# A change to a kernel

A Trainium2 kernel in raw Bass. Each change is traced through the code before it is run; then its result is given, and at the end why.

## The inputs

From the reference program:

~~~python
kernel_name = 'mk_xattn_ffn_d4_seqx_r8_612d60'
~~~

The reference program's inputs, by name, type and shape:

~~~text
x: float32 [8, 128, 128]
ctx_1024: float32 [8, 128, 128]
L0_xattn_wq_w: float32 [128, 128]
L0_xattn_wq_b: float32 [128]
L0_xattn_wk_w: float32 [128, 128]
L0_xattn_wk_b: float32 [128]
L0_xattn_wv_w: float32 [128, 128]
L0_xattn_wv_b: float32 [128]
L0_xattn_wo_w: float32 [128, 128]
L0_xattn_wo_b: float32 [128]
L0_ffn_Wg: float32 [128, 8]
L0_ffn_gamma: float32 [8, 128]
L0_ffn_beta: float32 [8, 128]
L0_ffn_W1: float32 [8, 128, 512]
L0_ffn_b1: float32 [8, 512]
L0_ffn_W2: float32 [8, 512, 128]
L0_ffn_b2: float32 [8, 128]
L1_xattn_Wk: float32 [128, 128]
L1_xattn_bk: float32 [128]
L1_xattn_Wv: float32 [128, 128]
L1_xattn_bv: float32 [128]
L1_xattn_Wq: float32 [16, 128, 128]
L1_xattn_bq: float32 [16, 128]
L1_xattn_Wo: float32 [2048, 128]
L1_xattn_bo: float32 [128]
L1_xattn_Wg: float32 [128, 512]
L1_xattn_bg: float32 [512]
L1_xattn_Wl: float32 [128, 512]
L1_xattn_bl: float32 [512]
L1_xattn_Wm: float32 [512, 128]
L1_xattn_bm: float32 [128]
L1_xattn_g1: float32 [128]
L1_xattn_b1: float32 [128]
L1_xattn_g2: float32 [128]
L1_xattn_b2: float32 [128]
L1_ffn_Wg: float32 [128, 16]
L1_ffn_bg: float32 [16]
L1_ffn_bias: float32 [16]
L1_ffn_W1: float32 [16, 128, 256]
L1_ffn_b1: float32 [16, 256]
L1_ffn_W2: float32 [16, 256, 128]
L1_ffn_b2: float32 [16, 128]
L2_xattn_Wq: float32 [128, 128]
L2_xattn_bq: float32 [128]
L2_xattn_Wk: float32 [128, 128]
L2_xattn_bk: float32 [128]
L2_xattn_Wv: float32 [128, 128]
L2_xattn_bv: float32 [128]
L2_xattn_Wo: float32 [128, 128]
L2_xattn_bo: float32 [128]
L2_ffn_router_w: float32 [8, 128]
L2_ffn_w_gate: float32 [8, 128, 512]
L2_ffn_w_up: float32 [8, 128, 512]
L2_ffn_w_down: float32 [8, 512, 128]
L3_xattn_w_sim: float32 [384]
L3_xattn_b_sim: float32 [1]
L3_xattn_W_qv: float32 [512, 128]
L3_xattn_b_qv: float32 [128]
L3_ffn_router_w: float32 [8, 128]
L3_ffn_router_b: float32 [8]
L3_ffn_w1: float32 [8, 128, 512]
L3_ffn_b1: float32 [8, 512]
L3_ffn_w2: float32 [8, 512, 128]
L3_ffn_b2: float32 [8, 128]
L3_ffn_gamma: float32 [128]
L3_ffn_beta: float32 [128]
~~~

## The kernel

This version passes the check below. Parts that the changes do not touch are left out, as marked.

~~~python
import concourse.bass as bass
from concourse import mybir
from contextlib import ExitStack
NB, P, D = 8, 128, 128
T = NB * P
H = 16
DH = D // H
E0, F0 = 8, 512
E1, F1 = 16, 256
E2, F2 = 8, 512
F3 = 512
FM = 512
# ... lines 13 to 17 left out
    at = 0
# ... lines 19 to 22 left out
_place(COLS, [("bq0", 1), ("bk0", 1), ("gamma0", E0), ("beta0", E0 + 1), ("b1_0", E0 * F0 // P),
              ("bk1", 1), ("bq1", H), ("bg1", FM // P), ("bl1", FM // P), ("b1_1", E1 * F1 // P),
              ("bq2", 1), ("bk2", 1), ("w1s", 1), ("w2s", 1), ("w3s", 1), ("b1_3", F3 // P)])
_place(ROWS, [("bv0", D), ("bo0", D), ("bv1", D), ("bo1", D), ("bm1", D), ("g1", D), ("be1", D),
# ... lines 27 to 37 left out
def pipelined(eng, order, groups, iterations, close):
    for stage, n, back in stages(order, groups, True, False):
        stage(0, n)
    close()
    if iterations > 1:
        with eng.Fori(1, iterations) as it:
            for stage, n, back in stages(order, groups, True, True):
                stage(it - back, n)
            close()
    for stage, n, back in stages(order, groups, False, True):
        stage(iterations - 1, n)
    close()
class Steps:
    def __init__(self, eng, sem):
        self.eng, self.sem, self.n = eng, sem, 0
# ... lines 53 to 55 left out
    def close(self):
# ... lines 57 to 60 left out
def build(nc, x_in, ctx_in, ctxT_in, cols_in, rows_in, sq_in, w0_in, w1q_in, w1o_in, w1m_in, w1_in,
# ... lines 62 to 69 left out
    with ctx:
        def sb(name, shape, dt=F32):
            return ctx.enter_context(nc.sbuf_tensor(name, shape, dt))
        def sem(name):
            return ctx.enter_context(nc.semaphore(name))
# ... lines 75 to 80 left out
        iv = sb("values_ctx", [P, NB, D])
        mv = sb("values_state", [P, NB, D])
        xm = iv
# ... lines 84 to 91 left out
        scratch = sb("scratch", [P, 10, 512])
        hT_all = sb("hidden", [P, 2, 4, 512])
        def part(at, **sizes):
            return scratch[:, at:at + 2, :].rearrange("p a (h t) -> p a h t", **sizes)
# ... lines 96 to 105 left out
        qmk = part(2, t=P)
        mva = part(4, t=D)
        heads = part(6, t=D)
        y_wide = scratch[:, 8, :]
        hT = hT_all
        normed = scratch[:, 4:8, :].rearrange("p (s a) t -> p s (a t)", s=2)
# ... lines 112 to 117 left out
        cw_wide = scratch[:, 0:4, :].rearrange("p (s a) t -> p s (a t)", s=2)
# ... lines 119 to 133 left out
        def head_part(pair, h):
            return pair[h // 8][:, h % 8 * D:(h % 8 + 1) * D]
        def head_group(raw, k):
            return raw[:, 8 * k:8 * k + 8, :].rearrange("p h d -> p (h d)")
# ... lines 138 to 144 stand in the diff
        mean_var = sb("mean_var", [P, NB, 2])
        var_eps = sb("var_eps", [P, NB])
        rstd = sb("rstd", [P, NB])
        neg_max = sb("neg_max", [P, 8, 4])
        neg_max8 = neg_max[:, :, :].rearrange("p (n a) i -> p n (a i)", a=2)
        UNITS = 2 * NB
# ... lines 151 to 156 stand in the diff
        self_arg = sb("self_arg", [P, 2, 4])
        self_exp = sb("self_exp", [P, 2, 4])
        self_w = sb("self_weight", [P, 2, 4])
        ranked = sb("ranked", [P, P + 8])
# ... lines 161 to 180 left out
        def col(name, i=0, n=1):
            at = COLS[name][0] + i
            return cols[:, bass.ds(at, n)] if not isinstance(at, int) else cols[:, at:at + n]
# ... lines 184 to 198 left out
        bank = [banks[i // 2][:, i % 2, :] for i in range(8)]
# ... lines 200 to 217 left out
        dve_steps = sem("dve_steps")
# ... lines 219 to 248 left out
        keptT_done = sem("keptT_done")
        v_kept_ready = sem("v_kept_ready")
        y_attn_done = sem("y_attn_done")
# ... lines 252 to 257 stand in the diff
        wide_probsT_ready = sem("wide_probsT_ready")
        qmk_ready = sem("qmk_ready")
        self_w_ready = sem("self_w_ready")
        mva_ready = sem("mva_ready")
# ... lines 262 to 264 left out
        headsT_ready = sem("headsT_ready")
# ... lines 266 to 342 left out
        class FFN:
            def __init__(self, experts, width, gated, first, bias, up_bias):
                self.E, self.FC, self.gated = experts, width // P, gated
                self.first, self.bias, self.up_bias = first, bias, up_bias
# ... lines 347 to 367 left out
        class Experts(FFN):
            def __init__(self, experts, width, gated, first, bias, before, cw_rows):
                super().__init__(experts, width, gated, first, bias, None)
# ... lines 371 to 429 left out
        def halves(eng, order, f, close, between={}, before_last=None, after_first=None):
# ... lines 431 to 535 left out
        def _(pool):
            st = Steps(pool, pool_steps)
            pool.memset(ident[:, :], 0.0).then_inc(st.sem, st.one())
            pool.memset(head_mask[:, :], 1.0).then_inc(st.sem, st.one())
            pool.memset(neg_half[:, :], -0.5).then_inc(st.sem, st.one())
            pool.memset(ones[:, :], 1.0).then_inc(st.sem, st.one())
# ... lines 542 to 689 left out
            def mlp_rows():
                pool.wait_ge(rows_wanted, 1)
                pool.sem_inc(rows_wanted, -1)
                pool.tensor_tensor(mv[:, :, :], xm[:, :, :], row_b("bm1"), ALU.add).then_inc(rows_added, 1)
                pool.tensor_tensor(x[:, :, :], x[:, :, :], row_b("be2"), ALU.add).then_inc(rows_added, 1)
# ... lines 695 to 703 left out
            def wide_attention():
                def self_products(it, n):
                    if n % 16 == 0:
                        pool.wait_ge(keys_ready, 3 + n // 16)
                    pool.wait_ge(qh_ready, n + 1)
                    tok = slice(n // 16 * 512, n // 16 * 512 + 512)
                    pool.tensor_tensor(scratch[:, 2 + n % 2, :], scratch[:, n % 2, :], qT[:, tok], ALU.mult)\
# ... lines 711 to 719 left out
                def add_row(it, n):
                    four = slice(0, 4) if n == 9 else slice(4, 8)
                    pool.tensor_tensor(xn[:, four, :], xn[:, four, :],
                                       row("bo1")[:, None, :].broadcast_to([P, 4, D]), ALU.add)\
# ... lines 724 to 742 left out
                pipelined(pool, [(lambda it, n: inverse_roots((0,)), (15,), 12), (self_values, range(32), 4),
# ... lines 744 to 748 left out
                          32, 1, st.close)
# ... lines 750 to 761 left out
            pool.memset(scratch[:, 8:10, :], 0.0).then_inc(st.sem, st.one())
# ... lines 763 to 777 left out
        def _(act):
            st = Steps(act, act_steps)
            def evacuate_transposed(dst, also=(), split=False, at=0):
                for half in range(2):
# ... lines 782 to 784 left out
                    act.activation(dst[:, tokens], bank[at + half][:, :], ACT.Copy).then_inc(st.sem, st.one())
                    if split:
                        act.activation(in_hi[:, 0, tokens], bank[at + half][:, :], ACT.Copy)\
# ... lines 788 to 794 left out
                st.close()
            def enter_halves(f, begun=False):
                def take(half):
# ... lines 798 to 801 left out
                    act.activation(in_hi[:, 0, tokens], source, ACT.Copy).then_inc(st.sem, st.one())
                    act.activation(xnT[:, tokens], source, ACT.Copy).then_inc(st.sem, st.one())
# ... lines 804 to 809 left out
            def enter_narrow(prune):
                for half in range(2):
                    tokens = slice(half * 512, (half + 1) * 512)
                    act.wait_ge(keys_projected, 2 * prune + half + 1)
                    act.activation(in_hi[:, 0, tokens], bank[2 + half][:, :], ACT.Identity,
                                   bias=col("bk2" if prune else "bk0")).then_inc(keys_rounded, 1)
                for half in range(2):
# ... lines 817 to 819 left out
                    act.activation(xnT[:, tokens], bank[half][:, :], ACT.Copy).then_inc(feat_ready, 1)
            def narrow_attention(prune):
                def exps(it, n):
                    act.wait_ge(neg_max_ready[prune], n + 1)
                    for i in range(8):
                        h = 8 * (n % 2) + i
                        act.activation(prob[:, n // 2 % 2, h, :], b8(n % (2 if prune else 3))[:, i, :], ACT.Exp,
                                       bias=neg_max8[:, n % 4, i:i + 1],
                                       accum_out=z[:, n // 2 % 2, h:h + 1]).then_inc(exps_done[prune], 1)
                def copy_first(it, n):
                    act.wait_ge(first_turned[prune], n + 1)
                    h = 8 * (n % 2)
                    act.activation(probT_all[n // 4 % 2][:, n // 2 % 2, h:h + 4, :], b4(6), ACT.Copy)\
                        .then_inc(first_copied[prune], 1)
                if prune:
                    pipelined(act, [(exps, range(UNITS), 1), (copy_first, range(UNITS), 2)], UNITS, 1, st.close)
                else:
                    pipelined(act, [(exps, range(UNITS), 1)], UNITS, 1, st.close)
            def round_heads():
                act.wait_ge(w1_attn_loaded, 32)
                for raw, hi in ((wq1, wq_hi), (wo1, wo_hi)):
                    for k in range(2):
                        act.activation(hi[k], head_group(raw, k), ACT.Copy).then_inc(attn_rounded, 1)
            def evacuate_context_keys():
                for half in range(2):
                    act.wait_ge(projected_act, half + 1)
                    act.activation(kT[:, half * 512:(half + 1) * 512], bank[2 + half][:, :], ACT.Identity,
                                   bias=col("bk1")).then_inc(keys_ready, 1)
            def evacuate_state_keys(it, half):
                act.wait_ge(projected_act, half + 3)
                act.activation(qT[:, half * 512:(half + 1) * 512], bank[2 + half][:, :], ACT.Identity,
                               bias=col("bk1")).then_inc(keys_ready, 1)
            def take_tokens(it, half):
# ... lines 853 to 855 left out
                act.activation(xnT[:, tokens], bank[4 + half][:, :], ACT.Copy).then_inc(feat_ready, 1)
                act.activation(in_hi[:, 0, tokens], bank[4 + half][:, :], ACT.Copy)\
                    .then_inc(input_hi_ready, 1)
            def wide_attention():
                def copy_probsT(it, n):
                    act.wait_ge(wide_probsT_done, n + 1)
                    act.activation(probT[:, 0, 4 * (n % 2):4 * (n % 2) + 4, :], b4(3), ACT.Copy)\
                        .then_inc(wide_probsT_ready, 1)
# ... lines 864 to 869 stand in the diff
                def exps(it, n):
                    act.wait_ge(wide_max_ready, n + 1)
                    for i in range(4):
                        act.activation(prob[:, 0, 4 * (n % 2) + i, :], b4(1 + n % 2)[:, i, :],
                                       ACT.Exp, bias=neg_max[:, n % 8, i:i + 1], scale=SC1,
                                       accum_out=z[:, 0, 4 * (n % 2) + i:4 * (n % 2) + i + 1])\
                            .then_inc(wide_probs_ready, 1)
                    act.activation(self_exp[:, n % 2, :], self_arg[:, n % 2, :], ACT.Exp)\
                        .then_inc(wide_probs_ready, 1)
# ... lines 879 to 886 stand in the diff
                act.activation(gap_exp[:, :], gap[:, :], ACT.Exp).then_inc(gap_exp_ready, 1)
            def ffn(f, enter=True, begun=False):
                tokens_in = enter_halves(f, begun) if enter else None
                def hidden(i, n):
                    half, e = n % 2, 2 * i + n // 2
                    for fc in range(f.FC):
# ... lines 893 to 896 left out
                        kw = {"bias": col(f.bias, e * f.FC + fc)} if f.bias else {}
# ... lines 898 to 902 left out
                halves(act, order, f, st.close, {2: router_exp} if f.E > 1 else {})
            def mixed(f):
                tokens_in = enter_halves(f)
                def first_layer(s, fc):
# ... lines 907 to 910 left out
                    kw = {"bias": col(f.bias, e * f.FC + fc)} if f.bias else {}
                    act.activation(h_full[:, j, :], bank[f.hidden_bank(s, fc)][:, :], f.first, **kw)\
                        .then_inc(first_ready, 1)
                def high_part(s, fc):
                    j = f.slot(s, fc)
                    act.wait_ge(weighted_ready, f.weighted_count(s, fc))
                    if f.gated:
                        act.activation(h_hi[:, j, :], bank[f.up_bank(s, fc)][:, :], ACT.Copy).then_inc(hi_ready, 1)
# ... lines 919 to 925 left out
                def round_first(e):
# ... lines 927 to 930 left out
                    act.activation(w_hi[:, e % 2, n], w_in[:, n], ACT.Copy).then_inc(w1_rounded, 1)
                def round_second(e):
# ... lines 933 to 937 left out
                    act.activation(w2_hi[:, e % 2, n], w_out[:, e % 2, n], ACT.Copy).then_inc(w2_rounded, 1)
                def copy_weights():
                    for half in range(2):
                        act.wait_ge(cw_turned, f.at["turned"] + half + 1)
                        act.activation(cwT[0:f.E, half * 512:(half + 1) * 512],
                                       bank[f.turned[half]][0:f.E, :], ACT.Copy).then_inc(cw_rows_ready, 1)
# ... lines 944 to 976 left out
                for half in range(2):
                    act.wait_ge(outputs_done, f.outputs_count(f.steps - 2 + half))
                    act.activation(y_feat[:, 4 * half:4 * half + 4, :], b4(f.sums[half]), ACT.Copy)\
# ... lines 980 to 983 left out
            for dst, half, at, done in ((xnT, 0, 4, feat_ready), (kT, 0, 6, feat_ready_dve),
# ... lines 985 to 987 left out
                act.activation(dst[:, half * 512:(half + 1) * 512], bank[at][:, :], ACT.Copy).then_inc(done, 1)
# ... lines 989 to 991 left out
            take_tokens(0, 0)
            evacuate_state_keys(0, 0)
# ... lines 994 to 1001 left out
            for g in range(2):
                act.wait_ge(x3_neg, 1)
                act.sem_inc(x3_neg, -1)
                for i in range(4):
                    b = 4 * g + i
                    act.activation(prob[:, 0, b, :], b4(g)[:, i, :], ACT.Exp,
                                   bias=neg_max[:, g, i:i + 1], accum_out=z[:, 0, b:b + 1])\
# ... lines 1009 to 1013 left out
            act.activation(batt2[:, :], batt[:, :], ACT.Exp, bias=bstat[:, 0:1],
# ... lines 1015 to 1019 left out
        def _(pe):
            def mm(o, l, rh, start=True, stop=True, **kw):
                return pe.matmul(o, l, rh, start=start, stop=stop, **kw)
            def transpose_half(half, src, at):
                pe.wait_ge(norm_tok_ready, 1)
                pe.sem_inc(norm_tok_ready, -1)
                for i in range(4):
                    t = pe.transpose(b4(at)[:, i, :], src[:, 4 * half + i, :], ident[:, :])
# ... lines 1028 to 1031 left out
            def project(weight, src, at, halves=(0, 1), done=projected):
                for half in halves:
                    mm(bank[at + half][:, :], weight, src[:, half * 512:(half + 1) * 512])\
                        .then_inc(done, 1)
            def project_tok(weight, src, at, halves=(0, 1)):
                for b in range(4 * halves[0], 4 * halves[-1] + 4):
                    m = mm(b4(at + b // 4)[:, b % 4, :], src[:, b * P:(b + 1) * P], weight)
                    if b % 4 == 3:
                        m.then_inc(projected, 1)
            def split_products(o, left, right, start, stop):
                mm(o, left(LOW), right(HIGH), start=start, stop=False)
                mm(o, left(HIGH), right(LOW), start=False, stop=False)
                return mm(o, left(HIGH), right(HIGH), start=False, stop=stop)
            def attention_output(prune, weight, half, at):
                pe.wait_ge(out_copied[prune], (2 if prune else 4) * (half + 1))
                for i in range(4):
                    b = 4 * half + i
                    m = mm(b4(at)[:, i, :], attT[:, b * P:(b + 1) * P], weight)
                m.then_inc(y_attn_done, 1)
            def narrow_attention(prune):
# ... lines 1052 to 1054 left out
                def scores(it, n):
# ... lines 1056 to 1065 left out
                    for left, right in ((q_b_lo, k_mask_hi), (q_b_hi, k_mask_lo), (q_b_hi, k_mask_hi)):
                        for g in range(2):
                            p = slice(32 * (2 * (n % 2) + g), 32 * (2 * (n % 2) + g) + 32)
                            m = mm(banks[n % slots][:, g, :], left[p, at, :],
# ... lines 1070 to 1072 left out
                def turn(it, n):
# ... lines 1074 to 1078 left out
                    for part, done in ((0, first_turned), (1, second_turned)):
# ... lines 1080 to 1083 left out
                        for i in range(4):
                            t = pe.transpose(b4(6 + part)[:, i, :],
                                             prob[:, n // 2 % 2, 8 * (n % 2) + 4 * part + i, :], ident[:, :])
                        t.then_inc(done[prune], 1)
                def head_outputs(o, source, turned, at):
                    for i in range(4):
                        for j in range(4):
                            h = 4 * j + i
                            m = mm(o[32 * j:32 * j + 32, :], source[:, at, h, :], turned[:, at, h, :],
                                   start=(i == 0), stop=(i == 3))
                    return m
                def values(it, n):
# ... lines 1096 to 1099 left out
                    pe.transpose(bank[7][:, 256:256 + P],
                                 r_wide[:, n // 2 % 4, :, :].rearrange("p h d -> p (h d)"), ident[:, :])
                    head_outputs(bank[7][:, 0:P], v_wide, probT_all[0], at).then_inc(out_done[prune], 1)
                def column_sums(it, n):
# ... lines 1104 to 1108 left out
                    for i in range(8):
                        own = slice(32 * (i % 4), 32 * (i % 4) + 32)
                        m = mm(bank[4 + n // 4 % 2][own, 0:P], inverse_column(n, i),
# ... lines 1112 to 1114 left out
                def turn_kept(it, n):
                    pe.wait_ge(kept_ready, n // 4 + 1)
                    pe.transpose(bank[4 + n // 4 % 2][:, P:2 * P], kept[:, :], ident[:, :])\
                        .then_inc(keptT_done, 1)
                def values_kept(it, n):
# ... lines 1120 to 1124 left out
                    for at in range(2):
                        pe.transpose(out_bank[:, at * P:at * P + P],
                                     r_wide[:, n // 4 % 2 * 2 + at, :, :].rearrange("p h d -> p (h d)"), ident[:, :])
# ... lines 1128 to 1139 left out
                if prune:
                    pipelined(pe, [(scores, range(UNITS), 0), (rest_queries, (0,), 0),
                                   (turn_kept, last, 4), (turn, range(UNITS), 2),
# ... lines 1143 to 1145 left out
                else:
                    pipelined(pe, [(scores, range(UNITS), 0), (rest_queries, (0,), 0),
                                   (values, range(1, UNITS, 2), 3), (turn, range(UNITS), 2),
                                   (first_output, (0,), 17)], UNITS, 1, lambda: None)
            def wide_attention():
                def queries(it, n):
                    h, tokens = n % 16, slice(n // 16 * 512, n // 16 * 512 + 512)
                    if n % 16 == 0:
                        pe.wait_ge(input_ready, 1)
                        pe.sem_inc(input_ready, -1)
                    if n == 0:
                        pe.wait_ge(attn_split, 1)
                    elif n == 8:
                        pe.wait_ge(attn_split, 3)
                    split_products(bank[0][:, :], lambda part: head_part((wq_lo, wq_hi)[part], h),
                                   lambda part: (in_lo, in_hi)[part][:, 0, tokens], True, True)\
                        .then_inc(heads_q_done, 1)
                def turn_state(it, n):
                    transpose_half(1, xn, 5)
                def state_rest(it, n):
                    pe.wait_ge(feat_ready, 1)
                    pe.sem_inc(feat_ready, -1)
                    project(w("wk1"), xnT, 2, (1,), projected_act)
# ... lines 1169 to 1182 stand in the diff
                        b = n // 16 * 4 + i
                        mm(b4(1 + n % 2)[:, i, :], qh[:, n % 2, i, :], kT[:, b * P:(b + 1) * P])
                def turn(it, n):
                    pe.wait_ge(wide_probs_ready, 5 * (n + 1))
                    if n == 20:
                        pe.wait_ge(y_read, 1)
                    for i in range(4):
                        t = pe.transpose(b4(3)[:, i, :], prob[:, 0, 4 * (n % 2) + i, :], ident[:, :])
                    t.then_inc(wide_probsT_done, 1)
                def values(it, n):
                    if n == 0:
                        pe.wait_ge(state_values_ready, 2)
                    pe.wait_ge(wide_probsT_ready, n + 1)
                    for i in range(4):
                        m = mm(b4(4)[:, i, :], probT[:, 0, 4 * (n % 2) + i, :], iv[:, n // 16 * 4 + i, :])
# ... lines 1198 to 1203 stand in the diff
                def output(it, n):
                    h = n % 16
                    if n == 0:
                        pe.wait_ge(attn_split, 2)
# ... lines 1208 to 1211 left out
                    pe.wait_ge(headsT_ready, n + 1)
# ... lines 1213 to 1217 left out
                def turn_sums(it, n):
                    pe.wait_ge(y_copied, 1 + n // 16)
                    for i in range(4):
                        t = pe.transpose(b4(3)[:, i, :], y_wide[:, i * P:(i + 1) * P], ident[:, :])
                    t.then_inc(y_turned, 1)
# ... lines 1223 to 1232 stand in the diff
                m.then_inc(router_done, 1)
            def turn_weights(experts):
                pe.wait_ge(cw_ready, 1)
                pe.sem_inc(cw_ready, -1)
# ... lines 1237 to 1240 left out
                for b in range(NB):
                    t = pe.transpose(b4(4 + b // 4)[0:experts, b % 4, :], cw[:, b, 0:experts], ident[:, :])
                t.then_inc(cwT_done, 1)
            def bias_products(b2, experts):
# ... lines 1245 to 1249 left out
                for b in range(NB):
                    m = mm(b4(4 + b // 4)[:, b % 4, :], cwT[0:experts, b * P:(b + 1) * P], b2[0:experts, :])
                m.then_inc(bias_done, 1)
            def ffn(f, b2=None, source=None, router=None):
# ... lines 1254 to 1284 left out
                def output(i, n):
# ... lines 1286 to 1293 left out
                    for t in range(4):
                        tokens = slice(t * P, (t + 1) * P)
                        for fc in range(f.FC):
                            m = mm(b4(f.output_bank(n))[:, t, :], hT[:, half, fc, tokens], f.w2(sub, fc),
# ... lines 1298 to 1308 left out
                if f.gated:
                    hidden(0, 0)
                    transpose_half(1, source, f.entry_bank(1))
                    output(0, 0)
                    hidden(0, 1)
                    routing()
                    output(0, 1)
                    return
                if f.E == 1:
# ... lines 1318 to 1320 left out
                    output(0, 0)
                    hidden(0, 1)
                    routing()
                    output(0, 1)
                    return
                halves(pe, [(hidden, range(4), 0), (output, range(4), 1)], f, lambda: None, {0: routing},
# ... lines 1327 to 1331 left out
            def mixed(f, b2, source, router):
# ... lines 1333 to 1373 left out
                def turn_weights():
# ... lines 1375 to 1378 left out
                    for half in range(2):
                        if f.gated and half == 1:
                            pe.wait_ge(outputs_read, f.read_count(0))
                        for i in range(4):
                            t = pe.transpose(b4(f.turned[half])[0:f.E, i, :], cw[:, 4 * half + i, 0:f.E],
                                             ident[:, :])
                        t.then_inc(cw_turned, 1)
                def plain_output(s):
# ... lines 1387 to 1400 left out
                    for t in range(4):
                        for fc in range(f.FC):
                            m = mm(b4(f.plain_banks[s])[:, t, :], h_full[:, f.slot(s, fc), t * P:(t + 1) * P],
                                   f.w2(sub, fc), start=(fc == 0), stop=(fc == f.FC - 1))
                    m.then_inc(outputs_done, 1)
                def output(s):
# ... lines 1407 to 1513 left out
            pe.transpose(bank[3][0:NB, 0:P], m_sim[:, :], ident[:, :]).then_inc(x3_mT, 1)
# ... lines 1515 to 1532 left out
            pe.transpose(bank[3][:, 256:256 + NB], batt[:, :], ident[0:NB, 0:NB]).then_inc(x3_bT, 1)
# ... lines 1534 to 1545 left out
        def _(dve):
            st = Steps(dve, dve_steps)
            def norm_stats(half, src, eps):
# ... lines 1549 to 1557 left out
                dve.tensor_scalar(var_eps[:, four], mean_var[:, four, 1], eps, None, ALU.add)\
# ... lines 1559 to 1561 left out
            def norm_apply(half, src, dst, give=None, gamma=None, shift=None, meanwhile=None):
# ... lines 1563 to 1573 left out
                for b in batches:
                    if gamma:
                        dve.scalar_tensor_tensor(dst[:, b, :], src[:, b, :], rstd[:, b:b + 1], shift(b),
                                                 ALU.mult, ALU.add).then_inc(st.sem, st.one())
# ... lines 1578 to 1591 left out
            def add_row_to_x(name):
                dve.tensor_tensor(x[:, :, :], x[:, :, :], row_b(name), ALU.add).then_inc(st.sem, st.one())
# ... lines 1594 to 1596 left out
            def copy_queries(prune, half):
                dve.wait_ge(projected, 1)
                dve.sem_inc(projected, -1)
                dve.tensor_scalar(qT[:, half * 512:(half + 1) * 512], bank[6 + half][:, :],
                                  col("bq2" if prune else "bq0"), SC0, ALU.add, ALU.mult)\
                    .then_inc(queries_ready, 1)
            def split_keys(prune):
                for half in range(2):
                    tokens = slice(half * 512, (half + 1) * 512)
                    dve.wait_ge(keys_rounded, 2 * prune + half + 1)
                    dve.scalar_tensor_tensor(in_lo[:, 0, tokens], bank[2 + half][:, :],
                                             col("bk2" if prune else "bk0"), in_hi[:, 0, tokens],
                                             ALU.add, ALU.subtract).then_inc(keys_split, 1)
            def copy_values(dst, at, bias, done=None):
                for half in range(2):
                    dve.wait_ge(projected, 1)
                    dve.sem_inc(projected, -1)
                    token, count = (done, 1) if done else (st.sem, st.one())
                    dve.tensor_tensor(dst[:, 4 * half:4 * half + 4, :], b4(at + half),
                                      row(bias)[:, None, :].broadcast_to([P, 4, D]), ALU.add)\
                        .then_inc(token, count)
            def attention_output(half, at):
# ... lines 1619 to 1624 left out
                dve.tensor_tensor(part, part, b4(at), ALU.add).then_inc(st.sem, st.one())
                norm_stats(half, x, 1e-5)
            def narrow_attention(prune):
                def maxima(it, n):
# ... lines 1629 to 1651 left out
                def scale_out(it, n):
                    dve.wait_ge(out_done[prune], n // 2 + 1)
                    at = n // 2 % 2
                    dve.tensor_copy(out_copy[:, at, :], bank[7][:, 0:P]).then_inc(st.sem, st.one())
                    dve.wait_ge(st.sem, st.n)
                    dve.tensor_tensor(attT[:, n // 2 * P:n // 2 * P + P], out_copy[:, at, :],
                                      bank[7][:, 256:256 + P], ALU.mult).then_inc(out_copied[prune], 1)
                def scale_kept(it, n):
                    dve.wait_ge(out_done[prune], n // 4 + 1)
                    out_bank = bank[4 + n // 4 % 2]
                    both = out_copy[:, :, :].rearrange("p b t -> p (b t)")
# ... lines 1663 to 1704 left out
                st.close()
                last = range(3, UNITS, 4)
                if prune:
                    pipelined(dve, [(pad, (0,), 0), (inverse_sums, range(UNITS), 2), (maxima, range(UNITS), 0),
# ... lines 1709 to 1711 left out
                                    (rank_second, last, 3)], UNITS, 1, st.close)
                else:
                    pipelined(dve, [(inverse_sums, range(UNITS), 2), (maxima, range(UNITS), 0),
                                    (rest_queries, (0,), 0), (scale_out, range(1, UNITS, 2), 3),
                                    (copy_both, range(UNITS), 2), (first_output, (0,), 17)], UNITS, 1, st.close)
# ... lines 1717 to 1726 stand in the diff
                        dve.sem_inc(projected, -1)
                        dve.tensor_tensor(mv[:, 4 * half:4 * half + 4, :], b4(4 + half),
                                          row("bv1")[:, None, :].broadcast_to([P, 4, D]), ALU.add)\
                            .then_inc(state_values_ready, 1)
                def second_tokens(it, n):
                    split_input(1)
                def low_headsT(it, n):
                    dve.wait_ge(headsT_hi_ready, n + 1)
                    dve.tensor_tensor(headsT_lo[:, n % 2, :], bank[5][:, :], headsT_hi32[:, n % 2, :],
# ... lines 1736 to 1742 stand in the diff
                    dve.tensor_tensor(m, m, own, ALU.max).then_inc(st.sem, st.one())
                    dve.wait_ge(st.sem, st.n)
                    dve.tensor_scalar(neg_max[:, n % 8, :], m, -SC1, None, ALU.mult).then_inc(st.sem, st.one())
                    dve.wait_ge(st.sem, st.n)
                    dve.scalar_tensor_tensor(self_arg[:, n % 2, :], own, SC1, neg_max[:, n % 8, :],
                                             ALU.mult, ALU.add).then_inc(wide_max_ready, 1)
                def weights(it, n):
# ... lines 1750 to 1752 left out
                    dve.tensor_tensor(total, z[:, 0, four], self_exp[:, n % 2, :], ALU.add)\
# ... lines 1754 to 1759 left out
                def heads_out(it, n):
                    dve.wait_ge(mva_ready, n + 1)
                    dve.wait_ge(pv_done, n + 1)
                    for i in range(4):
                        dve.scalar_tensor_tensor(heads[:, n % 2, i, :], b4(4)[:, i, :],
                                                 r[:, 0, 4 * (n % 4) + i:4 * (n % 4) + i + 1],
                                                 mva[:, n % 2, i, :], ALU.mult, ALU.add)\
                            .then_inc(heads_ready, 1)
                def residual(it, n):
# ... lines 1769 to 1773 left out
                    dve.tensor_tensor(att[:, four, :], xn[:, four, :], b4(3), ALU.add).then_inc(y_read, 1)
# ... lines 1775 to 1780 left out
                def variance(it, n):
# ... lines 1782 to 1785 left out
                    dve.tensor_scalar(var_eps[:, 0:4], mean_var[:, 0:4, 1], 1e-6, None, ALU.add)\
# ... lines 1787 to 1792 left out
                def scale(it, b):
# ... lines 1794 to 1797 left out
                    for i in (b, b + 1):
                        dve.scalar_tensor_tensor(xm[:, i, :], att[:, i, :], rstd[:, i:i + 1], row("be1"),
                                                 ALU.mult, ALU.add).then_inc(st.sem, st.one())
                    if b == 2:
# ... lines 1802 to 1810 stand in the diff
            def route(experts, biases, give=(), at=7):
                dve.wait_ge(router_done, 1)
                dve.sem_inc(router_done, -1)
                lg = logits[:, :, 0:experts]
# ... lines 1815 to 1818 left out
                for bias in biases:
                    dve.wait_ge(st.sem, st.n)
                    dve.tensor_tensor(lg, lg, row(bias)[:, None, :].broadcast_to([P, NB, experts]), ALU.add)\
# ... lines 1822 to 1837 left out
                dve.tensor_scalar(w_a[:, :], gap_exp[:, :], 1.0, None, ALU.add).then_inc(st.sem, st.one())
# ... lines 1839 to 1854 left out
                dve.tensor_tensor(cw[:, :, 0:experts], cw[:, :, 0:experts], cw_b[:, :, 0:experts], ALU.add)\
# ... lines 1856 to 1868 left out
            def add_biases():
                dve.wait_ge(bias_done, 1)
                dve.sem_inc(bias_done, -1)
                for half in range(2):
                    part = x[:, 4 * half:4 * half + 4, :]
                    dve.tensor_tensor(part, part, b4(4 + half), ALU.add).then_inc(st.sem, st.one())
# ... lines 1875 to 1882 left out
            def scaled_input(e, sub, halves=(0, 1)):
                for half in halves:
                    tokens = slice(half * 512, (half + 1) * 512)
                    for part in (in_hi, normed):
                        dve.tensor_scalar(part[:, sub, tokens], kT[:, tokens], col("gamma0", e),
                                          col("beta0", e), ALU.mult, ALU.add).then_inc(st.sem, st.one())
# ... lines 1889 to 1891 left out
            def ffn(f, finish, between={}, before_last=None):
                def gate(half, fc):
# ... lines 1894 to 1896 left out
                    dve.scalar_tensor_tensor(h, up, col(f.up_bias, fc), h, ALU.add, ALU.mult)\
# ... lines 1898 to 1900 left out
                def output(i, n):
# ... lines 1902 to 1908 left out
                order = [(output, range(4), 1)]
                if f is ffn0:
                    order.insert(0, (next_input, (0, 2), 0))
                st.close()
                if f.gated:
# ... lines 1914 to 1917 left out
                    output(0, 0)
                    before_last(gate)
                    output(0, 1)
                    return
                halves(dve, order, f, st.close, between, before_last)
            def combine(e, n, ps):
                for t in range(4):
                    b = 4 * (n % 2) + t
                    dve.scalar_tensor_tensor(x[:, b, :], ps[:, t, :], cw[:, b, bass.ds(e, 1)],
                                             x[:, b, :], ALU.mult, ALU.add).then_inc(st.sem, st.one())
            def mixed(f, biases):
# ... lines 1929 to 1933 left out
                def weigh(s, fc):
# ... lines 1935 to 1940 left out
                    else:
# ... lines 1942 to 1945 left out
                        dve.scalar_tensor_tensor(h if fc == 0 else source, source, col(f.bias, e * f.FC + fc),
                                                 cw_wide[:, e % 2, half * 512:(half + 1) * 512],
                                                 ALU.add, ALU.mult).then_inc(weighted_ready, 1)
# ... lines 1949 to 1962 left out
                st.close()
# ... lines 1964 to 1987 left out
            def add_sums(half):
# ... lines 1989 to 1991 left out
                dve.tensor_tensor(x[:, f_half, :], x[:, f_half, :], b4(half), ALU.add)\
                    .then_inc(st.sem, st.one())
                dve.wait_ge(st.sem, st.n)
            def residual_into(dst):
                def finish(e, n, ps):
                    part = dst[:, 4 * n:4 * n + 4, :]
                    dve.tensor_tensor(part, part, ps, ALU.add).then_inc(st.sem, st.one())
# ... lines 1999 to 2007 left out
            copy_values(iv, 4, "bv0", values_copied)
# ... lines 2009 to 2021 left out
            def weights0():
                route(E0, [], give=[cw_ready])
                dve.tensor_tensor(cw_sum[:, :], w_a[:, :], w_b[:, :], ALU.add).then_inc(st.sem, st.one())
                dve.wait_ge(st.sem, st.n)
                for b in range(NB):
                    dve.scalar_tensor_tensor(x[:, b, :], xn[:, b, :], cw_sum[:, b:b + 1], x[:, b, :],
                                             ALU.mult, ALU.add).then_inc(st.sem, st.one())
# ... lines 2029 to 2033 left out
            dve.wait_ge(input_ready, 2)
            dve.sem_inc(input_ready, -2)
            norm_apply(0, x, xn, norm_tok_ready)
            norm_stats(1, x, 1e-5)
            split_input(0)
            norm_apply(1, x, xn, norm_tok_ready)
            copy_values(iv, 6, "bv1")
            wide_attention()
            mlp_norm(1)
            dve.sem_inc(rows_wanted, 1)
            def first_block_norm(gate):
                norm_stats(0, mv, 1e-6)
                gate(1, 0)
# ... lines 2047 to 2069 left out
            copy_values(iv, 4, "bv2", values_copied)
# ... lines 2071 to 2080 left out
            def add_features(banks):
                dve.wait_ge(st.sem, st.n)
                for half in range(2):
# ... lines 2084 to 2086 left out
                    dve.tensor_tensor(part, part, b4(banks + half), ALU.add).then_inc(st.sem, st.one())
# ... lines 2088 to 2092 left out
            dve.tensor_scalar(qT[:, :], xnT[:, :], col("w3s"), col("w2s"), ALU.mult, ALU.add)\
# ... lines 2094 to 2118 left out
            dve.tensor_tensor(m_sim[:, :], m_sim[:, :], bank[2][:, 0:NB], ALU.add)\
                .then_inc(st.sem, st.one())
            dve.wait_ge(st.sem, st.n)
            dve.tensor_scalar(m_sim[:, :], m_sim[:, :], row("bsim"), None, ALU.add)\
# ... lines 2123 to 2173 left out
            dve.tensor_tensor(mv[:, :, :], xn[:, :, :], row_b("b2_3"), ALU.add).then_inc(st.sem, st.one())
# ... lines 2175 to 2180 left out
def kernel(**inputs):
# ... lines 2182 to 2189 left out
    def weights(a):
# ... lines 2191 to 2205 left out
    sq = np.concatenate([
# ... lines 2207 to 2209 left out
        weights(g["L3_xattn_W_qv"][None])[0]], axis=1)
# ... lines 2211 to 2232 left out
~~~

## The check

Each version is built for the chip and then run in the instruction-level simulator with its race detector on. The run must end, and the outputs must be finite and agree with the reference within bounds. A version can fail by a data race, a semaphore race, a deadlock, NaN or inf, wrong values, a read of memory that it has not written, or a refusal by the build. The simulator fills memory that was never written with NaN and refuses most reads of bytes that still belong to an earlier tile.

## Change 1, to the kernel above

~~~diff
--- before.py
+++ after.py
@@ -138,7 +138,7 @@
         b2_0 = sb("b2_0", [E0, D])
         b2_1 = sb("b2_1", [E1, D])
         ident = sb("identity", [P, P])
-        ones = sb("ones", [P, 1])
+        ones = sb("ones", [P, 32])
         neg_half = sb("neg_half", [P, NB])
         expert_no = sb("expert_number", [P, E1])
         stats = sb("stats", [P, NB, 6])
@@ -151,6 +151,7 @@
         r_wide = sb("inverse_sums_wide", [P, 4, H, DH])
         r_spread = scratch[:, 8:10, :].rearrange("p a t -> p (a t)")
         out_copy = sb("att_unscaled", [D, 2, P])
+        own_copy = out_copy
         row_max = sb("row_max", [P, 2, 4])
         z = sb("exp_sums", [P, 2, H])
         r = sb("inverse_sums", [P, 2, H])
@@ -252,6 +253,8 @@
         heads_q_done = sem("heads_q_done")
         qh_ready = sem("qh_ready")
         wide_scores_done = sem("wide_scores_done")
+        own_sums_done = sem("own_sums_done")
+        own_sums_copied = sem("own_sums_copied")
         wide_max_ready = sem("wide_max_ready")
         wide_probs_ready = sem("wide_probs_ready")
         wide_probsT_done = sem("wide_probsT_done")
@@ -864,6 +867,14 @@
                 def round_headsT(it, n):
                     act.wait_ge(headsT_done, n + 1)
                     act.activation(headsT_hi[:, n % 2, :], bank[5][:, :], ACT.Copy).then_inc(headsT_hi_ready, 1)
+                def queries(it, n):
+                    act.wait_ge(heads_q_done, n + 1)
+                    act.activation(scratch[:, n % 2, :], bank[0][:, :], ACT.Identity, bias=col("bq1", n % 16))\
+                        .then_inc(qh_ready, 1)
+                def copy_own(it, n):
+                    act.wait_ge(own_sums_done, n + 1)
+                    act.activation(own_copy[:, n % 2, :], bank[7][:, n % 2 * P:n % 2 * P + P], ACT.Copy)\
+                        .then_inc(own_sums_copied, 1)
                 def copy_sums(it, n):
                     act.wait_ge(wo_done, 1 + n // 16)
                     act.activation(y_wide, bank[6][:, :], ACT.Copy).then_inc(y_copied, 1)
@@ -879,8 +890,9 @@
                 def enter_mlp(it, n):
                     enter_halves(mlp1)
                 pipelined(act, [(take_tokens, (1,), 0), (evacuate_state_keys, (1,), 0), (enter_mlp, (0,), 35),
-                                (round_headsT, range(32), 5), (copy_probsT, range(32), 3),
-                                (exps, range(32), 2), (copy_sums, (15, 31), 6)], 32, 1, st.close)
+                                (copy_probsT, range(32), 3), (exps, range(32), 2), (copy_own, range(32), 1),
+                                (queries, range(32), 0), (round_headsT, range(32), 4),
+                                (copy_sums, (15, 31), 6)], 32, 1, st.close)
             def router_exp():
                 act.wait_ge(gap_ready, 1)
                 act.sem_inc(gap_ready, -1)
@@ -1169,14 +1181,17 @@
                     project_tok(w("wv1"), xnT, 4, (0,))
                     pe.wait_ge(keys_ready, 4)
                     project_tok(w("wv1"), xnT, 4, (1,))
-                def self_scores(it, n):
-                    if n > 0:
-                        pe.wait_ge(wide_max_ready, n)
+                def own_sums(it, n):
                     pe.wait_ge(qmk_ready, n + 1)
                     for i in range(4):
-                        at = 4 * (n % 2) + i
-                        m = mm(bank[7][:, at:at + 1], qmk[:, n % 2, i, :], ones[:, :])
-                    m.then_inc(wide_scores_done, 1)
+                        m = mm(bank[7][32 * i:32 * i + 32, n % 2 * P:n % 2 * P + P], ones[:, :], qmk[:, n % 2, i, :])
+                    m.then_inc(own_sums_done, 1)
+                def turn_own(it, n):
+                    if n > 1:
+                        pe.wait_ge(wide_max_ready, n - 1)
+                    pe.wait_ge(own_sums_copied, n + 1)
+                    pe.transpose(bank[7][:, 256 + n % 2 * P:256 + n % 2 * P + P], own_copy[:, n % 2, :], ident[:, :])\
+                        .then_inc(wide_scores_done, 1)
                 def scores(it, n):
                     pe.wait_ge(qh_ready, n + 1)
                     for i in range(4):
@@ -1198,6 +1213,8 @@
                     m.then_inc(pv_done, 1)
                 def turn_heads(it, n):
                     pe.wait_ge(heads_ready, 4 * (n + 1))
+                    if n > 0:
+                        pe.wait_ge(headsT_ready, n)
                     for i in range(4):
                         t = pe.transpose(b4(5)[:, i, :], heads[:, n % 2, i, :], ident[:, :])
                     t.then_inc(headsT_done, 1)
@@ -1223,10 +1240,11 @@
                 def enter_mlp(it, n):
                     pe.wait_ge(wide_max_ready, 32)
                     transpose_half(0, iv, mlp1.entry_bank(0))
-                pipelined(pe, [(queries, range(32), 0), (turn_state, (0,), 0), (self_scores, range(32), 1),
-                               (output, range(32), 6), (turn_heads, range(32), 4), (values, range(32), 3),
-                               (turn_sums, (15, 31), 7), (turn, range(32), 2), (scores, range(32), 0),
-                               (state_rest, (0,), 1), (enter_mlp, (0,), 34)], 32, 1, lambda: None)
+                pipelined(pe, [(queries, range(32), 0), (turn_state, (0,), 0), (own_sums, range(32), 1),
+                               (output, range(32), 6), (turn_heads, range(32), 4), (turn_own, range(32), 1),
+                               (values, range(32), 3), (turn_sums, (15, 31), 7), (turn, range(32), 2),
+                               (scores, range(32), 0), (state_rest, (0,), 1), (enter_mlp, (0,), 34)],
+                          32, 1, lambda: None)
             def route(weight, experts, src, at=7):
                 for b in range(NB):
                     m = mm(bank[at][:, b * experts:(b + 1) * experts], src[:, b * P:(b + 1) * P], weight)
@@ -1717,10 +1735,6 @@
             def mlp_norm(half, *args):
                 norm_half(half, att, xm, 1e-6, norm_tok_ready, "g1", lambda b: row("be1"), *args)
             def wide_attention():
-                def queries(it, n):
-                    dve.wait_ge(heads_q_done, n + 1)
-                    dve.tensor_scalar(scratch[:, n % 2, :], bank[0][:, :], col("bq1", n % 16), None, ALU.add)\
-                        .then_inc(qh_ready, 1)
                 def state_values(it, n):
                     for half in range(2):
                         dve.wait_ge(projected, 1)
@@ -1736,7 +1750,7 @@
                                       ALU.subtract).then_inc(headsT_ready, 1)
                 def maxima(it, n):
                     dve.wait_ge(wide_scores_done, n + 1)
-                    own = bank[7][:, 4 * (n % 2):4 * (n % 2) + 4]
+                    own = bank[7][:, 256 + n % 2 * P:256 + n % 2 * P + P:32]
                     m = row_max[:, n % 2, :]
                     dve.tensor_reduce(m, b4(1 + n % 2), X_AX, ALU.max).then_inc(st.sem, st.one())
                     dve.wait_ge(st.sem, st.n)
@@ -1802,9 +1816,9 @@
                         dve.wait_ge(st.sem, st.n)
                         dve.sem_inc(norm_tok_ready, 1)
                 st.close()
-                pipelined(dve, [(low_headsT, range(32), 5), (heads_out, range(32), 4), (weights, range(32), 3),
-                                (queries, range(32), 0), (state_values, (0,), 2), (maxima, range(32), 1),
-                                (second_tokens, (0,), 2), (residual, (15, 31), 7),
+                pipelined(dve, [(heads_out, range(32), 4), (weights, range(32), 3), (state_values, (0,), 2),
+                                (maxima, range(32), 1), (low_headsT, range(32), 4), (second_tokens, (0,), 2),
+                                (residual, (15, 31), 7),
                                 (lambda it, n: split_input(0), (0,), 37),
                                 (statistics, (0, 2), 23), (variance, (0,), 26), (centre, (0, 2), 27),
                                 (scale, (0, 2), 30)], 32, 1, st.close)
~~~

### Trace

1. The hunks, in order.
   - `ones` grows from [P, 1] to [P, 32].
   - `own_copy` is a new name for `out_copy` [D, 2, P].
   - Semaphores `own_sums_done` and `own_sums_copied` are added.
   - ACT gains `queries` (bank 0 to `scratch[:, n % 2, :]`) and `copy_own` (bank 7 to `own_copy`).
   - The ACT stage list is reordered: `copy_own` has lag 1, `queries` lag 0, and `round_headsT` goes from lag 5 to 4.
   - PE `self_scores` is replaced by `own_sums` (bank 7, columns 0 to 255) and `turn_own` (bank 7, columns 256 to 511).
   - PE `turn_heads` gains a wait on `headsT_ready`.
   - The PE list has `own_sums` in the place of `self_scores` and `turn_own` after `turn_heads`, both at lag 1; the other stages keep their order.
   - DVE loses `queries`.
   - DVE `maxima` reads columns of bank 7 with step 32.
   - The DVE list is reordered, with `low_headsT` at lag 4.

2. Is `ones` at [P, 32] filled, and is the matmul legal? `pool.memset(ones[:, :], 1.0)` fills the whole tile, whatever its width. `ones` is the stationary operand, so M = 32 and K = 128. The moving operand `qmk[:, n % 2, i, :]` is 128 columns. The output is `bank[7][32 * i:32 * i + 32, ...]`, 32 partitions starting at 0, 32, 64 or 96. The Trainium skill's TensorE page allows column tiles at these starts. Each row of quadrant i holds the sum over partitions for block i. Shapes and meaning agree.

3. Does the transposed form give `maxima` the right numbers? `own_copy[j, t]` is the sum for block j // 32 at token t. The transpose puts it at [t, 256 + n % 2 * 128 + j]. The slice `256 + n % 2 * P:256 + n % 2 * P + P:32` takes j = 0, 32, 64, 96, four columns in block order. That is the former [P, 4] operand.

4. Who writes `own_copy` before its read? `copy_own(n)` writes slot n % 2 and `turn_own(n)` waits `own_sums_copied >= n + 1`. A rewrite by `copy_own(n + 2)` follows `own_sums_done >= n + 3`, incremented by a PE matmul issued after `turn_own(n)`; matmuls complete in program order. The slot is safe. The other uses of `out_copy` that are printed are in `narrow_attention`.

5. The trips need the tick rule. The body of `stages` is left out, but its uses fix it: `copy_sums` for 15 at lag 6, then `turn_sums` and `residual` for 15 at lag 7, then `statistics` for 0 at lag 23, give ticks 21, 22, 22, 23, a chain that works only if item n with lag L runs in tick n + L. Within a tick, stages follow the list.

6. ACT, tick 0. Of the listed stages only `queries(0)` is due. It waits `heads_q_done >= 1`, which PE `queries(0)` gives, and then raises `qh_ready` to 1. PE tick 0 runs `queries(0)`, `turn_state(0)`, and `scores(0)`, which waits `qh_ready >= 1`. Tick 0 gets through on the waits that are printed.

7. ACT, tick 1. The list begins `(take_tokens, (1,), 0), (evacuate_state_keys, (1,), 0)`, and both items are 1 with lag 0, so both run in tick 1. Then come `copy_own(0)` (0 + 1) and `queries(1)` (1 + 0). So ACT must pass `evacuate_state_keys` with half = 1 before it reaches `copy_own(0)` or `queries(1)`. Its wait is `act.wait_ge(projected_act, half + 3)`, that is 4.

8. Who raises `projected_act` to 4? `evacuate_context_keys` waits 1 and 2, `evacuate_state_keys(0, 0)` waits 3, and the fourth increment belongs to state half 1: `project(w("wk1"), xnT, 2, (1,), projected_act)` in PE `state_rest`. With halves (1,) it gives one increment. It also needs `feat_ready`, which `take_tokens` with half 1 supplies first on ACT. The earlier increments are in unprinted lines, but their waits account for exactly three.

9. Where is `state_rest` on PE? `(state_rest, (0,), 1)` puts it in tick 1, after `scores` in the list. PE tick 1 is therefore: `queries(1)`, `own_sums(0)`, `turn_own(0)`, `scores(1)`, `state_rest(0)`.
   - `own_sums(0)` waits `qmk_ready >= 1`. Pool `self_products(0)` waits `keys_ready >= 3` and `qh_ready >= 1`; neither needs ACT tick 1.
   - `turn_own(0)` skips its `n > 1` wait, then waits `own_sums_copied >= 1`.
   - That increment comes only from ACT `copy_own(0)`, which stands behind `evacuate_state_keys` in ACT's tick 1.

10. The circle is closed: ACT at `projected_act >= 4` needs PE `state_rest(0)`; PE stands earlier, at `own_sums_copied >= 1`, which needs ACT `copy_own(0)`, queued after that ACT wait. Could a queue look past a wait? The skill's TensorE page gives ACT as strict FIFO and lets PE pull only weight loads ahead, so neither passes. A second circle lies behind it: `scores(1)` waits `qh_ready >= 2`, which only ACT `queries(1)` now gives, also behind the same ACT wait.

11. Why did the old order pass here? `queries(1)` ran on DVE, whose tick 1 needed nothing from ACT tick 1, and `self_scores(0)` needed only Pool's `qmk_ready`. PE thus reached `state_rest(0)` while ACT was blocked. Moving `queries` to ACT and adding `copy_own` created the dependence.

12. Remaining places, briefly. `turn_heads(n)` waits `headsT_ready >= n`, met by `low_headsT(n - 1)` in DVE tick n + 3, before `heads_out(n)` in tick n + 4. That wait adds no circle.
    For bank 7, `copy_own(n)` follows `exps(n - 1)` on ACT, hence `maxima(n - 1)`, so those two reads are ordered. `own_sums(n)` is not: its chain through `qmk_ready` and `qh_ready` reaches only `wide_max_ready >= n - 1`, so it may write bank 7 while `maxima(n - 1)` reads other columns of it. The removed wait was `pe.wait_ge(wide_max_ready, n)`. The skill's PSUM page calls such overlap a collision even at disjoint columns. The first such pair is `own_sums(1)` with `maxima(0)`, in PE tick 2.

13. Weighing: the bank 7 overlap is possible on some schedules and first arises in tick 2, and `maxima(0)` itself needs `turn_own(0)`. The circle in tick 1 holds on every schedule and comes earlier. The forecast is that PE and ACT stop for ever near the start of the wide attention.

Verdict before the run: it deadlocks (chance of passing: 3 in 100).

### Result

The version failed with a data race.

~~~text
PsumBankConflict: PSUM bank conflict (core 0): PE WRITE(banks3) and the earlier DVE READ(banks3) both use PSUM bank 7, partitions 0-31, and nothing orders them: the earlier instruction is DVE instruction #353 and engine PE is only synchronized with DVE instructions through #351.
Prior Instruction I-8372 : DVE TensorTensor out=[dt.float32@values_ctx_set+512:[[1024, 128], [1, 512]]] in=[dt.float32@banks3_set+512:[[1024, 128], [1, 512]], dt.float32@rows_set+256:[[1953, 128], [0, 4], [1, 128]]] op=AluOpType.add  update:S[dve_steps]++1
Current Instruction I-3975 :  PE Matmult wait:S[qmk_ready]>=1 out=[dt.float32@banks3_set+512:[[1024, 32], [1, 128]]] in=[dt.float32@scratch_set+1024:[[5120, 128], [1, 128]], dt.float32@ones_set:[[32, 128], [1, 32]]] start_tensor_calc=True stop_tensor_calc=True tile_size=(128, 32) tile_position=(0, 0) 
~~~

## Trying a fix

The message pairs PE's first `own_sums(0)` matmul, I-3975, with DVE #353, I-8372: the second-half read in `copy_values(iv, 6, "bv1")`, also in bank 7. PE knows DVE only through #351. Formerly DVE `queries(0)` followed that copy and raised `qh_ready`, so Pool's `qmk_ready` carried the order to PE; moving `queries` to ACT cut it. PE needs a signal raised after the copy completes; DVE's start of `wide_attention` is the place, keeping `queries` on ACT. The same slip recurs for n > 0: `own_sums(n)` lacks the old `wide_max_ready >= n`, so `maxima(n - 1)` may still read bank 7 (step 12). Behind both lies step 10's circle, which `state_rest` placed before `turn_own` opens.

~~~diff
--- before.py
+++ after.py
@@ -256,4 +256,5 @@
         own_sums_done = sem("own_sums_done")
         own_sums_copied = sem("own_sums_copied")
+        own_bank_free = sem("own_bank_free")
         wide_max_ready = sem("wide_max_ready")
         wide_probs_ready = sem("wide_probs_ready")
@@ -1183,4 +1184,8 @@
                     project_tok(w("wv1"), xnT, 4, (1,))
                 def own_sums(it, n):
+                    if n == 0:
+                        pe.wait_ge(own_bank_free, 1)
+                    else:
+                        pe.wait_ge(wide_max_ready, n)
                     pe.wait_ge(qmk_ready, n + 1)
                     for i in range(4):
@@ -1242,7 +1247,8 @@
                     transpose_half(0, iv, mlp1.entry_bank(0))
                 pipelined(pe, [(queries, range(32), 0), (turn_state, (0,), 0), (own_sums, range(32), 1),
+                               (state_rest, (0,), 1),
                                (output, range(32), 6), (turn_heads, range(32), 4), (turn_own, range(32), 1),
                                (values, range(32), 3), (turn_sums, (15, 31), 7), (turn, range(32), 2),
-                               (scores, range(32), 0), (state_rest, (0,), 1), (enter_mlp, (0,), 34)],
+                               (scores, range(32), 0), (enter_mlp, (0,), 34)],
                           32, 1, lambda: None)
             def route(weight, experts, src, at=7):
@@ -1816,4 +1822,6 @@
                         dve.wait_ge(st.sem, st.n)
                         dve.sem_inc(norm_tok_ready, 1)
+                dve.wait_ge(st.sem, st.n)
+                dve.sem_inc(own_bank_free, 1)
                 st.close()
                 pipelined(dve, [(heads_out, range(32), 4), (weights, range(32), 3), (state_values, (0,), 2),
~~~

DVE raises `own_bank_free` only after its copies finish, and PE waits for it before touching bank 7; later sums wait for the preceding `maxima`. With `state_rest(0)` ahead of `turn_own(0)`, ACT gets its fourth `projected_act` and reaches `copy_own(0)`. The new waits name work of earlier ticks, so no new circle appears. Remaining risks are one more semaphore, left-out waits in Pool and DVE stages, and another order that `queries` on DVE used to carry. Chance of passing: 77 in 100.

The patched version passed the check.

The run confirms that the patched version passes; it was not run on a chip. The patch cures the fault: a DVE signal after the copy orders the first bank 7 write. It also rules out the overlap of `own_sums(n)` with `maxima(n - 1)`, which step 12 finds unsafe, and so makes the `n > 1` wait in `turn_own` redundant. No run tested the `wide_max_ready` wait or the move of `state_rest` alone, so no run shows either to be needed. The ground for the first is step 12, a wait that the change itself dropped; the ground for the second is steps 7 to 10.

## Why change 1 failed

The rule that decides the case: a semaphore orders only the work that is ordered before its increments, and a queue's order covers only its own engine. DVE's strict FIFO, given by the skill's TensorE page, covered the copy before the change only because DVE `queries(0)` raised `qh_ready` after it.

The fault could show on a chip too: the skill's PSUM page says a matmul write and a VectorE read of one bank and quadrant at the same time raise `PSUM_COLLISION`, with wrong data. Whether the two would overlap in time on a chip was not tested.

The trace in hindsight. Step 11 says that "`self_scores(0)` needed only Pool's `qmk_ready`" and never asks what stood behind that semaphore. Following it to `qh_ready`, and to the removed `dve.tensor_scalar(...)`, would have shown the loss. Step 12's "The first such pair is `own_sums(1)` with `maxima(0)`" holds for `maxima` alone and misses an earlier DVE reader of bank 7, the copy before the loop. Step 13 is false in saying that the bank 7 overlap "first arises in tick 2", since `own_sums(0)` stands in tick 1. It ranked wrongly for that reason, as step 9 itself puts `own_sums(0)` ahead of `turn_own(0)`, where the circle would bite.

The circle of steps 7 to 10 still follows from the printed lines and the tick rule that step 5 infers, but no run showed it, since the race stopped the first check and the patched version has it already opened: there `state_rest` stands before `turn_own` in PE's list.

To carry over. When a step moves to another engine but keeps its semaphore, list every wait that leaned on the old engine's queue order, and check the first trip against what used the same PSUM bank or the same bytes before the loop.
